# A change to a kernel

A Trainium2 kernel in Tile for eight cores. Each change is traced through the code before it is run; then its result is given, and at the end why.

## The inputs

From the reference program:

~~~python
kernel_name = 'mk_seq_preln_d1_jaxref_r8_9bf31f'
~~~

The reference program's inputs, by name, type and shape, before any split over the cores:

~~~text
L0_attn_hidden_states: bfloat16 [8, 512, 128]
L0_attn_Wq: bfloat16 [128, 512]
L0_attn_Wk: bfloat16 [128, 512]
L0_attn_Wv: bfloat16 [128, 512]
L0_attn_Wbeta: bfloat16 [128, 64]
L0_attn_Wtg: bfloat16 [128, 64]
L0_attn_mode_logits: bfloat16 [8, 8]
L0_attn_log_decay: bfloat16 [8, 8]
L0_attn_omega_log_scale: bfloat16 [8, 8]
L0_attn_Wg: bfloat16 [128, 512]
L0_attn_Wo: bfloat16 [512, 128]
L0_ffn_gate_w: bfloat16 [8, 128]
L0_ffn_w13_weight: bfloat16 [8, 512, 128]
L0_ffn_w2_weight: bfloat16 [8, 128, 256]
~~~

## The kernel

This version passes the check below.

~~~python
import math
from concourse import mybir
import concourse.bass as bass
from concourse.kernels.custom_comms.mesh import tile_mesh_allgather_device, tile_mesh_alltoall_device
F32 = mybir.dt.float32
BF = mybir.dt.bfloat16
I32 = mybir.dt.int32
ALU = mybir.AluOpType
AF = mybir.ActivationFunctionType
AX = mybir.AxisListType
R8 = ("core_a", "core_b", "hbm")
GROUPS = [list(range(8))]
def input_shard_spec():
    return {
        "L0_attn_Wq": (None, R8),
        "L0_attn_Wk": (None, R8),
        "L0_attn_Wv": (None, R8),
        "L0_attn_Wg": (None, R8),
        "L0_attn_Wbeta": (None, R8),
        "L0_attn_Wtg": (None, R8),
        "L0_attn_mode_logits": (R8, None),
        "L0_attn_log_decay": (R8, None),
        "L0_attn_omega_log_scale": (R8, None),
    }
def kernel(tc, ins, outs):
    nc = tc.nc
    class Engine:
        def __init__(self, eng):
            self.eng, self.pin = eng, False
        def __getattr__(self, name):
            call = getattr(self.eng, name)
            def made(*args, **kw):
                ins = call(*args, **kw)
                if self.pin:
                    tc.keep_in_program_order(ins)
                return ins
            return made
    V, A, P, T = Engine(nc.vector), Engine(nc.scalar), Engine(nc.gpsimd), Engine(nc.tensor)
    PE = T
    x_in = ins["L0_attn_hidden_states"]
    out = outs[0]
    from contextlib import ExitStack
    with tc.psum_pool(name="ps", bufs=2) as psp, ExitStack() as stack, ExitStack() as phase:
        keep = stack.enter_context(tc.sbuf_pool(name="keep", bufs=1))
        pools = {"c": phase.enter_context(tc.sbuf_pool(name="cst", bufs=1)),
                 "w": phase.enter_context(tc.sbuf_pool(name="wrk", bufs=2))}
        _nm = [0]
        def ct(shape, dt, name):
            return (keep if name in KEEP else pools['c']).tile(shape, dt, name=name)
        def wt(shape, dt, tag, bufs=2):
            _nm[0] += 1
            return pools['w'].tile(shape, dt, name="%s_%d" % (tag, _nm[0]), tag=tag, bufs=bufs)
        KEEP = ("mine", "eps5", "idf", "idb")
        PSB = {"a": 2, "b": 1, "c": 2, "d": 2, "e": 1}
        def pt(tag, dt=F32, cols=512):
            _nm[0] += 1
            return psp.tile([128, cols], dt, name="ps%s_%d" % (tag, _nm[0]), tag="ps" + tag, bufs=PSB[tag])
        def mm(o, l, r, start=True, stop=True):
            return PE.matmul(o, l, r, start=start, stop=stop, skip_group_check=True)
        xt = {}
        def load_x(c4):
            t = wt([128, 8, 128], BF, "xt")
            nc.sync.dma_start(out=t[:], in_=x_in[:, c4 * 128:(c4 + 1) * 128, :].rearrange("b t d -> t b d"))
            xt[c4] = t
        Wq = ct([128, 2, 64], BF, "Wq")
        Wk = ct([128, 2, 64], BF, "Wk")
        Wv = ct([128, 64], BF, "Wv")
        Wg = ct([128, 64], BF, "Wg")
        Wgt = ct([128, 16], BF, "Wgt")
        par = ct([128, 24], BF, "par")
        for j, n in enumerate(("mode_logits", "log_decay", "omega_log_scale")):
            nc.scalar.dma_start(out=par[:, j * 8:j * 8 + 8], in_=ins["L0_attn_" + n][0:1, :].to_broadcast([128, 8]))
        load_x(0)
        for w, n in ((Wq, "Wq"), (Wk, "Wk")):
            nc.sync.dma_start(out=w[:, 0, :], in_=ins["L0_attn_" + n][:, :])
            nc.sync.dma_start(out=w[:, 1, :], in_=ins["L0_attn_" + n][:, :])
        nc.sync.dma_start(out=Wv[:], in_=ins["L0_attn_Wv"][:, :])
        nc.sync.dma_start(out=Wg[:], in_=ins["L0_attn_Wg"][:, :])
        nc.scalar.dma_start(out=Wgt[:, 0:8], in_=ins["L0_attn_Wtg"][:, :])
        nc.scalar.dma_start(out=Wgt[:, 8:16], in_=ins["L0_attn_Wbeta"][:, :])
        load_x(1)
        eps6 = ct([128, 1], F32, "eps6")
        P.memset(eps6[:], 1e-6)
        eps5 = ct([128, 1], F32, "eps5")
        P.memset(eps5[:], 1e-5)
        pidx = ct([128, 1], I32, "pidx")
        for q in range(4):
            P.iota(pidx[32 * q:32 * q + 32], pattern=[[0, 1]], base=0, channel_multiplier=1)
        tpi = wt([128, 512], I32, "kg", 10)
        P.iota(tpi[:], pattern=[[1, 512]], base=0, channel_multiplier=0)
        idf = ct([128, 128], F32, "idf")
        P.memset(idf[:], 1.0)
        P.affine_select(out=idf[:], in_=idf[:], pattern=[[-1, 128]], compare_op=ALU.is_equal, fill=0.0, base=0, channel_multiplier=1)
        idb = ct([128, 128], BF, "idb")
        P.tensor_copy(idb[:], idf[:])
        tri = ct([128, 128], F32, "tri")
        P.memset(tri[:], 1.0)
        P.affine_select(out=tri[:], in_=tri[:], pattern=[[1, 128]], compare_op=ALU.is_ge, fill=0.0, base=0, channel_multiplier=-1)
        t4 = tri[:].rearrange("p (a b) -> p a b", a=4)
        P.affine_select(out=t4, in_=t4, pattern=[[-32, 4], [0, 32]], compare_op=ALU.is_ge, fill=0.0, base=0, channel_multiplier=1)
        P.affine_select(out=t4, in_=t4, pattern=[[32, 4], [0, 32]], compare_op=ALU.is_ge, fill=0.0, base=31, channel_multiplier=-1)
        ntri = ct([128, 128], F32, "ntri")
        P.tensor_scalar(ntri[:], tri[:], -1.0, None, op0=ALU.mult)
        perm = ct([128, 2, 2, 32], BF, "perm")
        id4 = idb[:].rearrange("p (a h b) -> p a h b", a=2, h=2)
        P.tensor_copy(perm[:, :, 0, :], id4[:, :, 1, :])
        P.tensor_scalar(perm[:, :, 1, :], id4[:, :, 0, :], -1.0, None, op0=ALU.mult)
        half = ct([128, 128], BF, "half")
        P.memset(half[:], 0.5)
        zer = ct([128, 128], BF, "zer")
        P.memset(zer[:], 0.0)
        selE = []
        for mp2 in range(2):
            s = ct([128, 128], BF, "selE%d" % mp2)[64:72]
            P.memset(s, 1.0)
            s2 = s.rearrange("p (a b) -> p a b", a=2)
            P.affine_select(out=s2, in_=s2, pattern=[[-2, 2], [0, 64]], compare_op=ALU.is_ge, fill=0.0, base=-4 * mp2, channel_multiplier=1)
            P.affine_select(out=s2, in_=s2, pattern=[[2, 2], [0, 64]], compare_op=ALU.is_ge, fill=0.0, base=1 + 4 * mp2, channel_multiplier=-1)
            selE.append(s)
        base = ct([128, 32], BF, "base")
        P.memset(base[:], 0.0)
        bm = base[96:128]
        P.affine_select(out=bm, in_=bm, pattern=[[1, 32]], compare_op=ALU.is_ge, fill=-30000.0, base=0, channel_multiplier=-1)
        RH = [ct([128, 16, 4, 32], BF, "RH%d" % i) for i in range(2)]
        for t in RH:
            for h in range(2):
                d = t[32 * h:32 * h + 32].rearrange("p q c t -> p q (c t)")
                V.tensor_copy(d, idb[32 * h:32 * h + 32, 32 * h:32 * h + 16].unsqueeze(2).to_broadcast([32, 16, 128]))
            V.tensor_copy(t[96:128].rearrange("p q c t -> p (q c) t"), base[96:128, :].unsqueeze(1).to_broadcast([32, 64, 32]))
        LA = ct([128, 16, 128], BF, "LA")
        P.memset(LA[0:64], 0.0)
        sg = ct([128, 128], BF, "sg")
        P.memset(sg[:], 0.0)
        g8 = sg[64:72]
        P.memset(g8, 1.0)
        s4 = g8.rearrange("p (a b) -> p a b", a=4)
        P.affine_select(out=s4, in_=s4, pattern=[[-2, 4], [0, 32]], compare_op=ALU.is_ge, fill=0.0, base=0, channel_multiplier=1)
        P.affine_select(out=s4, in_=s4, pattern=[[2, 4], [0, 32]], compare_op=ALU.is_ge, fill=0.0, base=1, channel_multiplier=-1)
        P.tensor_copy(sg[96:128].rearrange("p (a b) -> p a b", a=4), idb[96:128, 96:128].unsqueeze(1).to_broadcast([32, 4, 32]))
        V.tensor_copy(LA[64:128], sg[64:128].unsqueeze(1).to_broadcast([64, 16, 128]))
        for t in RH:
            V.memset(t[64:96], 0.0)
        RG = {}
        NB = 2
        kqI = []
        for i in range(NB):
            t = ct([128, 33, 64], BF, "kqI%d" % i)
            kqI.append(t)
        def fill_ident():
            for t in kqI:
                for h in range(2):
                    V.tensor_copy(t[64 * h:64 * h + 64, 32, :], idb[64 * h:64 * h + 64, 64 * h:64 * h + 64])
        A.preload_act_table_set("natural_log_exp_and_others")
        def ln_rows(src, dst, nt, order=None):
            st = wt([128, nt, 6], F32, "bst")
            mv = wt([128, nt, 2], F32, "bmv")
            for i in range(nt):
                V.bn_stats(st[:, i, :], src[:, i, :])
            for i in range(nt):
                V.bn_aggr(mv[:, i, :], st[:, i, :])
            with order or ExitStack():
                A.activation(mv[:, :, 1], mv[:, :, 1], AF.Ln, bias=eps5[:])
                A.activation(mv[:, :, 1], mv[:, :, 1], AF.Exp, scale=-0.5)
            for i in range(nt):
                V.tensor_scalar(dst[:, i, :], src[:, i, :], mv[:, i, 0:1], mv[:, i, 1:2], op0=ALU.subtract, op1=ALU.mult)
        def norm_x(c4, late=False):
            xn = wt([128, 8, 128], BF, "xn", 1)
            ln_rows(xt[c4], xn, 8, tc.issue_after(relog.ins) if late and c4 < 2 else None)
            return xn
        normed = {0: norm_x(0)}
        parf = ct([128, 24], F32, "parf")
        V.tensor_copy(parf[:], par[:])
        mx = ct([128, 1], F32, "mx")
        V.tensor_reduce(mx[:], parf[:, 0:8], axis=AX.X, op=ALU.max)
        we = ct([128, 8], F32, "we")
        V.tensor_scalar(we[:], parf[:, 0:8], mx[:], None, op0=ALU.subtract)
        A.activation(we[:], we[:], AF.Exp)
        wsum = ct([128, 1], F32, "wsum")
        V.tensor_reduce(wsum[:], we[:], axis=AX.X, op=ALU.add)
        V.reciprocal(wsum[:], wsum[:])
        V.tensor_scalar(we[:], we[:], wsum[:], 0.125, op0=ALU.mult, op1=ALU.mult)
        vsel = ct([128, 2, 4, 4, 32], BF, "vsel")
        for m in range(8):
            V.tensor_scalar(vsel[:, m // 4, :, m % 4, :], idb[:].rearrange("p (c t) -> p c t", c=4), we[:, m:m + 1], -1.0, op0=ALU.mult, op1=ALU.mult)
        lrho = ct([128, 8], F32, "lrho")
        lt = ct([128, 8], F32, "lt")
        A.activation(lt[:], parf[:, 8:16], AF.Abs)
        A.activation(lt[:], lt[:], AF.Exp, scale=-1.0)
        A.activation(lt[:], lt[:], AF.Ln, bias=1.0)
        V.tensor_scalar(lrho[:], parf[:, 8:16], -1.0, 0.0, op0=ALU.mult, op1=ALU.min)
        V.tensor_tensor(out=lrho[:], in0=lrho[:], in1=lt[:], op=ALU.subtract)
        pf = ct([128, 1], F32, "pf")
        V.tensor_copy(pf[:], pidx[:])
        V.tensor_scalar(pf[:], pf[:], -math.log(10000.0) / 32.0, None, op0=ALU.mult)
        freq = ct([128, 2, 2], F32, "freq")
        for h in range(2):
            sl = slice(64 * h, 64 * h + 64)
            V.tensor_copy(freq[sl], parf[sl, 16:24].rearrange("p (mq mp m2) -> p m2 mp mq", mq=2, mp=2)[:, h])
        A.activation(freq[:], freq[:], AF.Exp, bias=pf[:])
        V.tensor_scalar(freq[:], freq[:], 1.0 / (2.0 * math.pi), None, op0=ALU.mult)
        fr = freq[:].rearrange("p a b -> p (a b)")
        tpf = wt([128, 512], F32, "qg", 10)
        V.tensor_copy(tpf[:], tpi[:])
        cosk = ct([128, 4, 512], BF, "cosk")
        sink = ct([128, 4, 512], BF, "sink")
        MAGIC = 12582912.0
        M4 = [128, 4, 128]
        hs_ = []
        for c4 in range(4):
            ts = slice(c4 * 128, c4 * 128 + 128)
            u = wt(M4, F32, "kg", 10)
            E = V if c4 < 2 else P
            E.tensor_tensor(out=u[:], in0=tpf[:, ts].unsqueeze(1).to_broadcast(M4), in1=fr.unsqueeze(2).to_broadcast(M4), op=ALU.mult)
            n = wt(M4, F32, "qg", 10)
            E.tensor_scalar(n[:], u[:], MAGIC, MAGIC, op0=ALU.add, op1=ALU.subtract)
            E.tensor_tensor(out=u[:], in0=u[:], in1=n[:], op=ALU.subtract)
            h_ = wt(M4, F32, "Kd", 10)
            i1 = A.activation(h_[:], u[:], AF.Sin, scale=math.pi)
            if c4 == 0:
                tc.keep_in_program_order(i1)
            A.activation(sink[:, :, ts], u[:], AF.Sin, scale=2.0 * math.pi)
            hs_.append(h_)
        def trig_cos(c4):
            ts = slice(c4 * 128, c4 * 128 + 128)
            h_ = hs_[c4]
            V.tensor_tensor(out=h_[:], in0=h_[:], in1=h_[:], op=ALU.mult)
            V.tensor_scalar(cosk[:, :, ts], h_[:], -2.0, 1.0, op0=ALU.mult, op1=ALU.add)
        def trig_rest(i):
            trig_cos(i + 1)
        relog = A.preload_act_table_set("natural_log_exp_and_others")
        tc.keep_in_program_order(relog)
        trig_cos(0)
        Vn, gT = {}, {}
        mine = ct([64, 8, 512], BF, "mine")
        qk = {}
        from contextlib import nullcontext
        def after(c4):
            return tc.issue_after(relog.ins) if c4 < 2 else nullcontext()
        def project(c4):
            if c4 in normed:
                xn = normed.pop(c4)
            else:
                xn = wt([128, 8, 128], BF, "xn", 1)
                st = wt([128, 8, 6], F32, "bst")
                mv = wt([128, 8, 2], F32, "bmv")
                for i in range(8):
                    V.bn_stats(st[:, i, :], xt[c4][:, i, :])
                    if i == 3:
                        yield
                for i in range(8):
                    V.bn_aggr(mv[:, i, :], st[:, i, :])
                with after(c4):
                    A.activation(mv[:, :, 1], mv[:, :, 1], AF.Ln, bias=eps5[:])
                with after(c4):
                    A.activation(mv[:, :, 1], mv[:, :, 1], AF.Exp, scale=-0.5)
                yield
                for i in range(8):
                    V.tensor_scalar(xn[:, i, :], xt[c4][:, i, :], mv[:, i, 0:1], mv[:, i, 1:2], op0=ALU.subtract, op1=ALU.mult)
                    if i == 3:
                        yield
            yield
            xT = wt([128, 8, 128], BF, "xT", 1)
            tp = pt("a", BF, 1024)
            for b in range(8):
                T.transpose(tp[:, b * 128:(b + 1) * 128], xn[:, b, :], idb[:])
            A.copy(xT[:].rearrange("p b t -> p (b t)"), tp[:])
            yield
            zp = pt("a")
            for b in range(8):
                mm(zp[:, b * 16:b * 16 + 16], xT[:, b, :], Wgt[:])
            z = zp[:, 0:128]
            ls = wt([128, 128], F32, "ls")
            mn = wt([128, 128], F32, "mn")
            A.activation(ls[:], z, AF.Abs)
            with after(c4):
                A.activation(ls[:], ls[:], AF.Exp, scale=-1.0)
            with after(c4):
                A.activation(ls[:], ls[:], AF.Ln, bias=1.0)
            V.scalar_tensor_tensor(out=mn[:], in0=z, scalar=0.0, in1=ls[:], op0=ALU.min, op1=ALU.subtract)
            mv = mn[:].rearrange("p (b k mq m4) -> p k mq m4 b", b=8, k=2, mq=2)
            gl = wt([128, 2, 4, 2, 8], F32, "gl", 1)
            for mq in range(2):
                V.tensor_tensor(out=gl[:, 0, :, mq, :], in0=mv[:, 0, mq], in1=lrho[:, 4 * mq:4 * mq + 4].unsqueeze(2).to_broadcast([128, 4, 8]), op=ALU.add)
                V.tensor_copy(gl[:, 1, :, mq, :], mv[:, 1, mq])
            g2 = gl[:, 0].rearrange("p a b c -> p (a b c)")
            b2 = gl[:, 1].rearrange("p a b c -> p (a b c)")
            V.tensor_scalar(g2, g2, math.log(1e-6), None, op0=ALU.max)
            yield
            res = {}
            first = True
            for n, W in (("k", Wk), ("q", Wq)):
                kn = wt([128, 8, 128], BF, n + "n", 1)
                ksw = wt([128, 8, 128], BF, n + "sw", 1)
                knf = kn[:].rearrange("p b t -> p (b t)")
                kwf = ksw[:].rearrange("p b t -> p (b t)")
                res[n] = (kn, ksw)
                for h in range(2):
                    cs = slice(512 * h, 512 * h + 512)
                    p1 = pt("a")
                    mm(p1[:], W[:].rearrange("p a b -> p (a b)"), xT[:, 4 * h:4 * h + 4, :].rearrange("p b t -> p (b t)"))
                    sq = wt([128, 512], BF, "sq", 1)
                    A.activation(sq[:], p1[:], AF.Square)
                    yield
                    if first:
                        first = False
                        gp = pt("b")
                        mm(gp[0:64, 0:128], g2, tri[:])
                        mm(gp[0:64, 128:256], b2, idf[:], True, False)
                        mm(gp[0:64, 128:256], g2, ntri[:], False, True)
                        rh = RG[c4] = RH[c4 % 2]
                        hl = wt([64, 2, 256], BF, "hl")
                        A.copy(hl[:, 0, :], gp[0:64, 0:256])
                        V.tensor_tensor(out=hl[:, 1, :], in0=gp[0:64, 0:256], in1=hl[:, 0, :], op=ALU.subtract)
                        for sp in range(2):
                            for m4 in range(4):
                                r = 64 + m4 * 2 + sp
                                dq = (nc.sync, nc.scalar if c4 == 0 else nc.sync)[sp]
                                dq.dma_start(out=rh[r:r + 1].rearrange("p q c t -> p q (c t)"), in_=hl[16 * m4:16 * m4 + 16, sp, 0:128])
                                src = hl[16 * m4:16 * m4 + 16, sp, 128:256].rearrange("q (c t) -> q c t", c=4)
                                dst = LA[32 * sp:32 * sp + 16, c4 * 4:c4 * 4 + 4, 32 * m4:32 * m4 + 32]
                                dq.dma_start(out=dst, in_=src)
                        yield
                    p2 = pt("b")
                    mm(p2[:], half[:], sq[:])
                    rn = wt([128, 512], F32, "rn", 1)
                    with after(c4):
                        A.activation(rn[:], p2[:], AF.Ln, bias=eps6[:])
                    with after(c4):
                        A.activation(rn[:], rn[:], AF.Exp, scale=-0.5)
                    V.tensor_tensor(out=knf[:, cs], in0=p1[:], in1=rn[:], op=ALU.mult)
                    yield
                    p3 = pt("b")
                    mm(p3[:], perm[:].rearrange("p a h b -> p (a h b)"), knf[:, cs])
                    A.copy(kwf[:, cs], p3[:])
                    yield
            qk[c4] = res
            vp = pt("a")
            for b in range(8):
                mm(vp[:, b * 64:b * 64 + 64], xT[:, b, :], Wv[:])
            Vn[c4] = wt([128, 512], BF, "Vn", 4)
            A.copy(Vn[c4][:], vp[:])
            yield
            gq = pt("a")
            for h in range(2):
                mm(gq[64 * h:64 * h + 64, :], Wg[:], xT[:, 4 * h:4 * h + 4, :].rearrange("p b t -> p (b t)"))
            eg = wt([128, 512], F32, "eg", 1)
            A.activation(eg[:], gq[:], AF.Abs)
            with after(c4):
                A.activation(eg[:], eg[:], AF.Exp, scale=-1.0)
            with after(c4):
                A.activation(eg[:], eg[:], AF.Ln, bias=1.0)
            V.scalar_tensor_tensor(out=eg[:], in0=gq[:], scalar=0.0, in1=eg[:], op0=ALU.min, op1=ALU.subtract)
            yield
            gT[c4] = wt([128, 512], BF, "gT", 4)
            with after(c4):
                A.activation(gT[c4][:], eg[:], AF.Exp)
        B4 = [128, 4, 8, 32]
        chunk = {}
        group = {}
        def turn(c):
            c4, ci = c // 4, c % 4
            kq = kqI[c % NB]
            ts = slice(c * 32, c * 32 + 32)
            ab = {}
            for n in ("k", "q"):
                kn, ksw = qk[c4][n]
                a = wt(B4, BF, "ra")
                b_ = wt(B4, BF, "rb")
                kb = kn[:, :, ci * 32:ci * 32 + 32].unsqueeze(1).to_broadcast(B4)
                sb = ksw[:, :, ci * 32:ci * 32 + 32].unsqueeze(1).to_broadcast(B4)
                P.tensor_tensor(out=b_[:], in0=sb, in1=sink[:, :, ts].unsqueeze(2).to_broadcast(B4), op=ALU.mult)
                V.tensor_tensor(out=a[:], in0=kb, in1=cosk[:, :, ts].unsqueeze(2).to_broadcast(B4), op=ALU.mult)
                ab[n] = (a[:].rearrange("p m b t -> p (m b) t"), b_[:].rearrange("p m b t -> p (m b) t"))
                if n == "k":
                    yield
            V.tensor_tensor(out=kq[:, 0:32, 0:32], in0=ab["k"][0], in1=ab["k"][1], op=ALU.add)
            yield
            P.tensor_tensor(out=kq[:, 0:32, 32:64], in0=ab["q"][0], in1=ab["q"][1], op=ALU.add)
            yield
        def pairs(c):
            c4, ci, g = c // 4, c % 4, c // 2
            kq = kqI[c % NB]
            if c % 2 == 0:
                group[g] = (wt([128, 32, 32], BF, "M", 3), wt([128, 32, 32], BF, "PT", 5))
            M, PT = group[g]
            Eb = wt([128, 32, 32], BF, "Eb", 2)
            dp = pt("b")
            mm(dp[:], LA[:, c, :], RG[c4][:, :, ci, :])
            Dp = wt([128, 16, 32], BF, "Dp", 3)
            A.activation(Dp[:].rearrange("p a t -> p (a t)"), dp[:], AF.Exp)
            D31 = wt([128, 16, 2], BF, "D31")
            V.tensor_copy(D31[:], Dp[:, :, 31:32].to_broadcast([128, 16, 2]))
            yield
            Kd = wt([128, 16, 64], BF, "Kd", 10)
            KV = wt([128, 16, 128], BF, "KV", 1)
            kg = wt([128, 32, 32], BF, "kg", 10)
            qg = wt([128, 32, 32], BF, "qg", 10)
            gC = wt([128, 32], BF, "gC", 10)
            def decay(mp2):
                ep = pt("b")
                mm(ep[:], selE[mp2], RG[c4][64:72, :, ci, :])
                A.activation(Eb[:, mp2 * 16:mp2 * 16 + 16, :].rearrange("p a t -> p (a t)"), ep[:], AF.Exp)
            def products(qd):
                mq, bh = qd // 2, qd % 2
                kp = pt("a")
                k3 = kp[:].rearrange("p (a f) -> p a f", a=4)
                for bb in range(4):
                    for m4 in (0, 1, 2, 3):
                        m2, mp2 = m4 % 2, m4 // 2
                        pr = mp2 * 16 + mq * 8 + bh * 4 + bb
                        hs = slice(64 * m2, 64 * m2 + 64)
                        mm(k3[32 * m4:32 * m4 + 32, bb, :], kq[hs, pr, 0:32], kq[hs, pr:33:32 - pr, :])
                A.copy(KV[:, qd * 4:qd * 4 + 4, :].rearrange("p a f -> p (a f)"), kp[:])
            def scale():
                j = slice((c % 2) * 16, (c % 2) * 16 + 16)
                V.tensor_tensor(out=M[:, j, :], in0=KV[:, :, 0:32], in1=Dp[:], op=ALU.mult)
                V.tensor_tensor(out=PT[:, j, :], in0=KV[:, :, 32:64], in1=Dp[:], op=ALU.mult)
                V.tensor_tensor(out=Kd[:].rearrange("p a (f w) -> p a f w", w=2), in0=KV[:, :, 64:128].rearrange("p a (f w) -> p a f w", w=2),
                                in1=D31[:].unsqueeze(2).to_broadcast([128, 16, 32, 2]), op=ALU.mult)
            products(0)
            yield
            decay(0)
            yield
            products(1)
            yield
            decay(1)
            yield
            products(2)
            yield
            products(3)
            V.tensor_tensor(out=kg[:], in0=kq[:, 0:32, 0:32], in1=Eb[:], op=ALU.mult)
            V.tensor_tensor(out=qg[:], in0=kq[:, 0:32, 32:64], in1=Eb[:], op=ALU.mult)
            V.tensor_copy(gC[:], Eb[:, :, 31])
            yield
            scale()
            chunk[c] = dict(kg=kg, qg=qg, gC=gC, Kd=Kd, PT=PT)
            yield
        def solve(c4):
            NA = wt([128, 32, 32, 2], BF, "NA", 1)
            for w in range(2):
                V.transpose(NA[:, :, :, w], group[2 * c4 + w][0][:].rearrange("p j t -> p t j"))
            X = wt([128, 32, 32, 2], BF, "X", 1)
            V.tensor_scalar(X[:], NA[:], -1.0, None, op0=ALU.mult)
            V.memset(X[:].rearrange("p t s w -> p (t s) w")[:, 0:1024:33, :], 1.0)
            for s in range(1, 31):
                nt = 31 - s
                shp = [128, nt, s, 2]
                tmp = wt([128, 512], BF, "xtmp", 2)
                tv = tmp[:, 0:nt * s * 2].rearrange("p (a b w) -> p a b w", a=nt, w=2)
                V.tensor_tensor(out=tv, in0=NA[:, s + 1:, s:s + 1, :].to_broadcast(shp),
                                in1=X[:, s:s + 1, 0:s, :].to_broadcast(shp), op=ALU.mult)
                V.tensor_tensor(out=X[:, s + 1:, 0:s, :], in0=X[:, s + 1:, 0:s, :], in1=tv, op=ALU.subtract)
            for w in range(2):
                XT = wt([128, 32, 32], BF, "XT", 4)
                V.transpose(XT[:].rearrange("p j t -> p t j"), X[:, :, :, w])
                for k in range(2):
                    chunk[c4 * 4 + 2 * w + k]["XT"] = XT
            yield
        state = [None, None]
        psO = [None]
        owed = []
        def step(c):
            ch = chunk[c]
            c4, ci = c // 4, c % 4
            old = list(state)
            live = old[0] is not None
            rs, us, Sg = [None] * 2, [None] * 2, [None] * 2
            for mq in range(2):
                S = old[mq]
                rp = pt("c")
                r3 = rp[:].rearrange("p (b d) -> p b d", b=8)
                mm(rp[:], vsel[:, mq, ci].rearrange("p a t -> p (a t)"), Vn[c4][:], True, not live)
                if live:
                    for b in range(8):
                        for m4 in range(4):
                            m2, mp2 = m4 % 2, m4 // 2
                            hs = slice(64 * m2, 64 * m2 + 64)
                            mm(r3[32 * m4:32 * m4 + 32, b, :], ch["kg"][hs, mp2 * 16 + mq * 8 + b, :], S[hs, mp2 * 8 + b, :], False, True)
                rs[mq] = wt([128, 8, 64], BF, "r")
                A.activation(rs[mq][:].rearrange("p b d -> p (b d)"), rp[:], AF.Copy, scale=-1.0)
                yield
            while owed:
                owed.pop()()
            if ci == 0:
                psO[0] = pt("e")
                mm(psO[0][:], zer[:], vsel[:, 0].rearrange("p c a t -> p (c a t)"), True, False)
            o3 = psO[0][:].rearrange("p (b t) -> p b t", b=4)
            for mq in range(2):
                S = old[mq]
                if live:
                    Sg[mq] = wt([128, 16, 64], BF, "Sg%d" % mq, 1)
                    for mp2 in range(2):
                        o = mp2 * 16 + mq * 8
                        P.tensor_tensor(out=Sg[mq][:, mp2 * 8:mp2 * 8 + 8, :], in0=S[:, mp2 * 8:mp2 * 8 + 8, :], in1=ch["gC"][:, o:o + 8].unsqueeze(2).to_broadcast([128, 8, 64]), op=ALU.mult)
                up = pt("c")
                u3 = up[:].rearrange("p (b d) -> p b d", b=8)
                j0 = (ci % 2) * 16 + mq * 8
                for b in range(8):
                    for m4 in range(4):
                        qs = slice(32 * m4, 32 * m4 + 32)
                        mm(u3[qs, b, :], ch["XT"][qs, j0 + b, :], rs[mq][qs, b, :])
                us[mq] = wt([128, 8, 64], BF, "u", 3)
                A.copy(us[mq][:].rearrange("p b d -> p (b d)"), up[:])
                yield
            for mq in range(2):
                u = us[mq]
                Sn = state[mq] = wt([128, 16, 64], BF, "S%d" % mq)
                for mp2 in range(2):
                    sp = pt("d")
                    s3 = sp[:].rearrange("p (b d) -> p b d", b=8)
                    if live:
                        mm(sp[:], idb[:], Sg[mq][:, mp2 * 8:mp2 * 8 + 8, :].rearrange("p b d -> p (b d)"), True, False)
                    for b in range(8):
                        for m2 in range(2):
                            m4 = mp2 * 2 + m2
                            qs = slice(32 * m4, 32 * m4 + 32)
                            mm(s3[64 * m2:64 * m2 + 64, b, :], ch["Kd"][qs, mq * 8 + b, :], u[qs, b, :], not live, True)
                    A.copy(Sn[:, mp2 * 8:mp2 * 8 + 8, :].rearrange("p b d -> p (b d)"), sp[:])
                yield
            def output():
                for mq in range(2):
                    j0 = (ci % 2) * 16 + mq * 8
                    for b in range(8):
                        bh, bb = b // 4, b % 4
                        oo = o3[64 * bh:64 * bh + 64, bb, ci * 32:ci * 32 + 32]
                        mm(oo, us[mq][:, b, :], ch["PT"][:, j0 + b, :], False, True)
                        if live:
                            for mp2 in range(2):
                                mm(oo, old[mq][:, mp2 * 8 + b, :], ch["qg"][:, mp2 * 16 + mq * 8 + b, :], False, True)
                if ci == 3:
                    for bh in range(2):
                        hs = slice(64 * bh, 64 * bh + 64)
                        V.tensor_tensor(out=mine[:, 4 * bh:4 * bh + 4, c4 * 128:c4 * 128 + 128], in0=o3[hs], in1=gT[c4][hs, :].rearrange("p (b t) -> p b t", b=4), op=ALU.mult)
            if c == 15:
                output()
            else:
                owed.append(output)
        def run(*gens):
            for gen in gens:
                for _ in gen:
                    pass
        run(project(0))
        fill_ident()
        for c in range(4):
            run(turn(c), pairs(c))
            if c == 1:
                trig_rest(0)
        run(solve(0), project(1))
        load_x(2)
        load_x(3)
        trig_rest(1)
        for c in range(4, 7):
            run(turn(c), pairs(c))
        trig_rest(2)
        for c in range(16):
            run(step(c))
            if c == 0:
                run(turn(7), pairs(7), solve(1), project(2))
            elif c < 9:
                run(turn(c + 7), pairs(c + 7))
                if c % 4 == 0:
                    run(solve(c // 4 + 1))
                    if c == 4:
                        run(project(3))
        for e in (V, A, P, T):
            e.pin = False
        phase.close()
        pools["c"] = stack.enter_context(tc.sbuf_pool(name="cst2", bufs=1))
        pools["w"] = stack.enter_context(tc.sbuf_pool(name="wrk2", bufs=2))
        every = ct([64, 8, 512], BF, "every")
        Wo = ct([64, 8, 128], BF, "Wo")
        nc.sync.dma_start(out=Wo[:], in_=ins["L0_attn_Wo"].rearrange("(h d) n -> d h n", d=64))
        w13s = ct([128, 32, 128], BF, "w13s")
        nc.sync.dma_start(out=w13s[:], in_=ins["L0_ffn_w13_weight"].rearrange("e (k p) d -> p (e k) d", p=128))
        w2s = ct([128, 8, 256], BF, "w2s")
        nc.sync.dma_start(out=w2s[:], in_=ins["L0_ffn_w2_weight"].rearrange("e p i -> p e i"))
        gws = ct([8, 128], BF, "gws")
        nc.sync.dma_start(out=gws[:], in_=ins["L0_ffn_gate_w"][:, :])
        w13T = ct([128, 32, 128], BF, "w13T")
        for g in range(4):
            tp = pt("d", BF, 1024)
            for i in range(8):
                PE.transpose(tp[:, i * 128:i * 128 + 128], w13s[:, g * 8 + i, :], idb[:])
            A.copy(w13T[:, g * 8:g * 8 + 8, :].rearrange("p a b -> p (a b)"), tp[:])
        w2T = ct([128, 8, 2, 128], BF, "w2T")
        for g in range(2):
            tp = pt("d", BF, 1024)
            for i in range(8):
                e = g * 4 + i // 2
                PE.transpose(tp[:, i * 128:i * 128 + 128], w2s[:, e, (i % 2) * 128:(i % 2) * 128 + 128], idb[:])
            A.copy(w2T[:, g * 4:g * 4 + 4].rearrange("p a k b -> p (a k b)"), tp[:])
        gwT = ct([128, 8], F32, "gwT")
        tp = pt("d", BF, 1024)
        PE.transpose(tp[:, 0:8], gws[:], idb[0:8, 0:8])
        V.tensor_copy(gwT[:], tp[:, 0:8])
        pid = nc.sync.partition_id()
        xo = ct([128, 4, 128], BF, "xo")
        nc.sync.dma_start(out=xo[:], in_=x_in[bass.ds(pid, 1), :, :].rearrange("o (n p) d -> p (o n) d", p=128))
        tile_mesh_alltoall_device(tc, every[:], mine[:], "R p S c -> S p R c", replica_groups=GROUPS)
        ap_ = pt("c")
        for n in range(4):
            for h in range(8):
                mm(ap_[:, n * 128:n * 128 + 128], every[:, h, n * 128:n * 128 + 128], Wo[:, h, :], h == 0, h == 7)
        x1 = ct([128, 4, 128], F32, "x1")
        V.tensor_tensor(out=x1[:].rearrange("p a b -> p (a b)"), in0=ap_[:], in1=xo[:].rearrange("p a b -> p (a b)"), op=ALU.add)
        xn2 = ct([128, 4, 128], F32, "xn2")
        ln_rows(x1, xn2, 4)
        tp2 = pt("d")
        for n in range(4):
            PE.transpose(tp2[:, n * 128:n * 128 + 128], xn2[:, n, :], idf[:])
        x2f = ct([128, 512], F32, "x2f")
        V.tensor_copy(x2f[:], tp2[:])
        x2b = ct([128, 512], BF, "x2b")
        A.copy(x2b[:], tp2[:])
        lp = pt("a")
        for n in range(4):
            mm(lp[:, n * 8:n * 8 + 8], x2f[:, n * 128:n * 128 + 128], gwT[:])
        l3 = lp[:, 0:32].rearrange("p (n e) -> p n e", n=4)
        mx4 = ct([128, 4], F32, "mx4")
        V.tensor_reduce(mx4[:], l3, axis=AX.X, op=ALU.max)
        sc = ct([128, 4, 8], F32, "sc")
        V.tensor_tensor(out=sc[:], in0=l3, in1=mx4[:].unsqueeze(2).to_broadcast([128, 4, 8]), op=ALU.subtract)
        A.activation(sc[:], sc[:], AF.Exp)
        V.tensor_reduce(mx4[:], sc[:], axis=AX.X, op=ALU.add)
        V.reciprocal(mx4[:], mx4[:])
        V.tensor_tensor(out=sc[:], in0=sc[:], in1=mx4[:].unsqueeze(2).to_broadcast([128, 4, 8]), op=ALU.mult)
        def rank_below(src, E, k, name):
            lo = ct([128, E, E], F32, name + "lo")
            P.memset(lo[:], 1.0)
            P.affine_select(out=lo[:], in_=lo[:], pattern=[[1, E], [-1, E]], compare_op=ALU.is_gt, fill=0.0, base=0, channel_multiplier=0)
            sh = [128, 4, E, E]
            a = src.unsqueeze(2).to_broadcast(sh)
            b = src.unsqueeze(3).to_broadcast(sh)
            gt = ct(sh, F32, name + "gt")
            eq = ct(sh, F32, name + "eq")
            for n in range(4):
                V.tensor_tensor(out=gt[:, n], in0=a[:, n], in1=b[:, n], op=ALU.is_gt)
                V.tensor_tensor(out=eq[:, n], in0=a[:, n], in1=b[:, n], op=ALU.is_equal)
                V.tensor_tensor(out=eq[:, n], in0=eq[:, n], in1=lo[:], op=ALU.mult)
            V.tensor_tensor(out=gt[:], in0=gt[:], in1=eq[:], op=ALU.add)
            rk = ct([128, 4, E], F32, name + "rk")
            V.tensor_reduce(rk[:], gt[:], axis=AX.X, op=ALU.add)
            V.tensor_scalar(rk[:], rk[:], k - 0.5, None, op0=ALU.is_lt)
            return rk
        gs = ct([128, 4, 4], F32, "gs")
        V.tensor_reduce(gs[:], sc[:].rearrange("p n (g e) -> p n g e", g=4), axis=AX.X, op=ALU.max)
        gm = rank_below(gs[:], 4, 2, "gr")
        V.tensor_tensor(out=sc[:].rearrange("p n (g e) -> p (n g) e", g=4), in0=sc[:].rearrange("p n (g e) -> p (n g) e", g=4),
                        in1=gm[:].rearrange("p n g -> p (n g)").unsqueeze(2).to_broadcast([128, 16, 2]), op=ALU.mult)
        em = rank_below(sc[:], 8, 2, "er")
        V.tensor_tensor(out=sc[:], in0=sc[:], in1=em[:], op=ALU.mult)
        V.tensor_reduce(mx4[:], sc[:], axis=AX.X, op=ALU.add)
        V.reciprocal(mx4[:], mx4[:])
        cb = ct([128, 4, 8], BF, "cb")
        V.tensor_tensor(out=cb[:], in0=sc[:], in1=mx4[:].unsqueeze(2).to_broadcast([128, 4, 8]), op=ALU.mult)
        act = ct([128, 8, 2, 512], BF, "act")
        for e in range(8):
            cp = pt("d")
            for n in range(4):
                mm(cp[:, n * 128:n * 128 + 128], cb[:, n, e:e + 1].to_broadcast([128, 128]), idb[:])
            xe = wt([128, 512], BF, "xe")
            V.tensor_tensor(out=xe[:], in0=cp[:], in1=x2b[:], op=ALU.mult)
            for k in range(2):
                gp = pt("a")
                mm(gp[:], w13T[:, e * 4 + k, :], x2b[:])
                sg = wt([128, 512], BF, "sg")
                A.activation(sg[:], gp[:], AF.Silu)
                upp = pt("c")
                mm(upp[:], w13T[:, e * 4 + 2 + k, :], xe[:])
                V.tensor_tensor(out=act[:, e, k, :], in0=upp[:], in1=sg[:], op=ALU.mult)
        yp = pt("b")
        for n in range(4):
            for e in range(8):
                for k in range(2):
                    mm(yp[:, n * 128:n * 128 + 128], act[:, e, k, n * 128:n * 128 + 128], w2T[:, e, k, :], e == 0 and k == 0, e == 7 and k == 1)
        yo = ct([128, 512], BF, "yo")
        V.tensor_tensor(out=yo[:], in0=yp[:], in1=x1[:].rearrange("p a b -> p (a b)"), op=ALU.add)
        yall = ct([128, 8, 512], BF, "yall")
        tile_mesh_allgather_device(tc, yall[:], yo[:], "R p c -> S p R c", replica_groups=GROUPS)
        for r in range(8):
            eng = nc.sync if r % 2 == 0 else nc.scalar
            eng.dma_start(out=out[r].rearrange("(n p) d -> p n d", p=128), in_=yall[:, r, :].rearrange("p (n d) -> p n d", n=4))
~~~

## The check

Each version is built for the chip and then run in the instruction-level simulator with its race detector on. The run must end, and the outputs must be finite and agree with the reference within bounds. A version can fail by a data race, a semaphore race, a deadlock, NaN or inf, wrong values, a read of memory that it has not written, or a refusal by the build. The simulator fills memory that was never written with NaN and refuses most reads of bytes that still belong to an earlier tile. Tile gives a tile its slot at its first write; tiles of one tag take their slots in the order in which the code first writes them, while other ready work may be reordered; a deadlock over slots is found when the kernel is built.

## Change 1, to the kernel above

~~~diff
--- before.py
+++ after.py
@@ -59,7 +59,7 @@
             return PE.matmul(o, l, r, start=start, stop=stop, skip_group_check=True)
         xt = {}
         def load_x(c4):
-            t = wt([128, 8, 128], BF, "xt")
+            t = wt([128, 8, 128], BF, "xt", 1)
             nc.sync.dma_start(out=t[:], in_=x_in[:, c4 * 128:(c4 + 1) * 128, :].rearrange("b t d -> t b d"))
             xt[c4] = t
         Wq = ct([128, 2, 64], BF, "Wq")
@@ -289,7 +289,7 @@
             res = {}
             first = True
             for n, W in (("k", Wk), ("q", Wq)):
-                kn = wt([128, 8, 128], BF, n + "n", 1)
+                kn = wt([128, 8, 128], BF, n + "n", 2)
                 ksw = wt([128, 8, 128], BF, n + "sw", 1)
                 knf = kn[:].rearrange("p b t -> p (b t)")
                 kwf = ksw[:].rearrange("p b t -> p (b t)")
@@ -368,20 +368,21 @@
                 b_ = wt(B4, BF, "rb")
                 kb = kn[:, :, ci * 32:ci * 32 + 32].unsqueeze(1).to_broadcast(B4)
                 sb = ksw[:, :, ci * 32:ci * 32 + 32].unsqueeze(1).to_broadcast(B4)
-                P.tensor_tensor(out=b_[:], in0=sb, in1=sink[:, :, ts].unsqueeze(2).to_broadcast(B4), op=ALU.mult)
+                E = P if c < 4 else V
+                E.tensor_tensor(out=b_[:], in0=sb, in1=sink[:, :, ts].unsqueeze(2).to_broadcast(B4), op=ALU.mult)
                 V.tensor_tensor(out=a[:], in0=kb, in1=cosk[:, :, ts].unsqueeze(2).to_broadcast(B4), op=ALU.mult)
                 ab[n] = (a[:].rearrange("p m b t -> p (m b) t"), b_[:].rearrange("p m b t -> p (m b) t"))
                 if n == "k":
                     yield
             V.tensor_tensor(out=kq[:, 0:32, 0:32], in0=ab["k"][0], in1=ab["k"][1], op=ALU.add)
             yield
-            P.tensor_tensor(out=kq[:, 0:32, 32:64], in0=ab["q"][0], in1=ab["q"][1], op=ALU.add)
+            E.tensor_tensor(out=kq[:, 0:32, 32:64], in0=ab["q"][0], in1=ab["q"][1], op=ALU.add)
             yield
         def pairs(c):
             c4, ci, g = c // 4, c % 4, c // 2
             kq = kqI[c % NB]
             if c % 2 == 0:
-                group[g] = (wt([128, 32, 32], BF, "M", 3), wt([128, 32, 32], BF, "PT", 5))
+                group[g] = (wt([128, 32, 32], BF, "M", 2), wt([128, 32, 32], BF, "PT", 5))
             M, PT = group[g]
             Eb = wt([128, 32, 32], BF, "Eb", 2)
             dp = pt("b")
@@ -395,7 +396,7 @@
             KV = wt([128, 16, 128], BF, "KV", 1)
             kg = wt([128, 32, 32], BF, "kg", 10)
             qg = wt([128, 32, 32], BF, "qg", 10)
-            gC = wt([128, 32], BF, "gC", 10)
+            gC = wt([128, 2, 2, 8, 2], BF, "gC", 10)
             def decay(mp2):
                 ep = pt("b")
                 mm(ep[:], selE[mp2], RG[c4][64:72, :, ci, :])
@@ -430,12 +431,13 @@
             products(3)
             V.tensor_tensor(out=kg[:], in0=kq[:, 0:32, 0:32], in1=Eb[:], op=ALU.mult)
             V.tensor_tensor(out=qg[:], in0=kq[:, 0:32, 32:64], in1=Eb[:], op=ALU.mult)
-            V.tensor_copy(gC[:], Eb[:, :, 31])
+            for mq in range(2):
+                V.tensor_copy(gC[:, mq], Eb[:].rearrange("p (a q b) t -> p q a b t", a=2, q=2)[:, mq, :, :, 31:32].to_broadcast([128, 2, 8, 2]))
             yield
             scale()
             chunk[c] = dict(kg=kg, qg=qg, gC=gC, Kd=Kd, PT=PT)
             yield
-        def solve(c4):
+        def solve(c4, E):
             NA = wt([128, 32, 32, 2], BF, "NA", 1)
             for w in range(2):
                 V.transpose(NA[:, :, :, w], group[2 * c4 + w][0][:].rearrange("p j t -> p t j"))
@@ -445,11 +447,11 @@
             for s in range(1, 31):
                 nt = 31 - s
                 shp = [128, nt, s, 2]
-                tmp = wt([128, 512], BF, "xtmp", 2)
+                tmp = wt([128, 512], BF, "xtmp", 1)
                 tv = tmp[:, 0:nt * s * 2].rearrange("p (a b w) -> p a b w", a=nt, w=2)
-                V.tensor_tensor(out=tv, in0=NA[:, s + 1:, s:s + 1, :].to_broadcast(shp),
+                E.tensor_tensor(out=tv, in0=NA[:, s + 1:, s:s + 1, :].to_broadcast(shp),
                                 in1=X[:, s:s + 1, 0:s, :].to_broadcast(shp), op=ALU.mult)
-                V.tensor_tensor(out=X[:, s + 1:, 0:s, :], in0=X[:, s + 1:, 0:s, :], in1=tv, op=ALU.subtract)
+                E.tensor_tensor(out=X[:, s + 1:, 0:s, :], in0=X[:, s + 1:, 0:s, :], in1=tv, op=ALU.subtract)
             for w in range(2):
                 XT = wt([128, 32, 32], BF, "XT", 4)
                 V.transpose(XT[:].rearrange("p j t -> p t j"), X[:, :, :, w])
@@ -489,9 +491,8 @@
                 S = old[mq]
                 if live:
                     Sg[mq] = wt([128, 16, 64], BF, "Sg%d" % mq, 1)
-                    for mp2 in range(2):
-                        o = mp2 * 16 + mq * 8
-                        P.tensor_tensor(out=Sg[mq][:, mp2 * 8:mp2 * 8 + 8, :], in0=S[:, mp2 * 8:mp2 * 8 + 8, :], in1=ch["gC"][:, o:o + 8].unsqueeze(2).to_broadcast([128, 8, 64]), op=ALU.mult)
+                    V.tensor_tensor(out=Sg[mq][:].rearrange("p a (f w) -> p a f w", w=2), in0=S[:].rearrange("p a (f w) -> p a f w", w=2),
+                                    in1=ch["gC"][:, mq].rearrange("p a b w -> p (a b) w").unsqueeze(2).to_broadcast([128, 16, 32, 2]), op=ALU.mult)
                 up = pt("c")
                 u3 = up[:].rearrange("p (b d) -> p b d", b=8)
                 j0 = (ci % 2) * 16 + mq * 8
@@ -545,7 +546,7 @@
             run(turn(c), pairs(c))
             if c == 1:
                 trig_rest(0)
-        run(solve(0), project(1))
+        run(solve(0, V), project(1))
         load_x(2)
         load_x(3)
         trig_rest(1)
@@ -555,11 +556,11 @@
         for c in range(16):
             run(step(c))
             if c == 0:
-                run(turn(7), pairs(7), solve(1), project(2))
+                run(turn(7), pairs(7), solve(1, P), project(2))
             elif c < 9:
                 run(turn(c + 7), pairs(c + 7))
                 if c % 4 == 0:
-                    run(solve(c // 4 + 1))
+                    run(solve(c // 4 + 1, (V, P)[c // 4 % 2 == 0]))
                     if c == 4:
                         run(project(3))
         for e in (V, A, P, T):
~~~

### Trace

**1. Hunks, in order.**
- `load_x`: tag "xt" drops from 2 slots to 1 (2048 B per partition each).
- `project`: tags "kn" and "qn" go from 1 slot to 2 (2048 B each).
- `turn`: the sine product and the q add run on `E`, which is P for c<4 and V otherwise.
- `pairs`: tag "M" drops from 3 slots to 2 (2048 B each). gC becomes [128,2,2,8,2], 128 B instead of 64 B, in 10 slots, written by two copies.
- `solve`: takes an engine `E`; "xtmp" drops from 2 slots to 1 (1024 B).
- `step`: Sg is one V instruction per mq instead of two P instructions.
- Callers: `solve(0, V)`, `solve(1, P)`, and `(V, P)[c // 4 % 2 == 0]` later.

**2. Space.** Changes per partition: xt −2048, kn and qn +4096, M −2048, xtmp −1024, gC +640. The sum is −384 B. All of these are in the "wrk" pool, and the passing kernel's total is not exceeded.

**3. xt with one slot: can the loads lock?** `load_x(0)` takes the slot. `load_x(1)` is written before any reader of xt[0] appears, so its DMA must wait for the release, which follows the `bn_stats` and `tensor_scalar` reads in `norm_x(0)`. Do those reads need anything behind the blocked DMA? They need xt[0], eps5 (P memset), and bst, bmv and xn slots that are all fresh. Everything on sync before `load_x(1)` is xt[0] and weights; Wgt and par are on scalar. The next sync DMAs after it are the rh and LA rows of `project(0)`, which `norm_x(0)` does not read. The wait therefore ends, even if sync issues strictly in order.

**4. xt, later trips.** `load_x(2)` stands after `run(solve(0, V), project(1))`, and `project(1)` holds the last read of xt[1]. That read comes after relog, through `after(c4)`, and relog has no tie to xt. `load_x(3)` comes next and waits for the reads of xt[2] in `project(2)`, run at c==0 of the step loop. On V ahead of those reads stand pairs(4..6), step(0), turn(7), pairs(7) and solve(1). Pairs 4..7 need RG[1] and LA rows, whose sync DMAs were issued in `project(1)`, before `load_x(2)`. The rh DMAs of `project(2)` sit behind `load_x(3)` on sync, but they follow the normalisation rather than feed it. No cycle closes; project(3) at c==4 finds xt[3].

**5. kn and qn with two slots.** More slots only loosen waits. ksw stays at 1: project(2) runs after turn(7), the last reader of qk[1], and project(3) after turn(11), the last reader of qk[2].

**6. M with two slots.** How many groups are alive at once? g=0 and 1 are written by pairs(0..3), then solve(0) transposes both into NA. g=2 and 3 come from pairs(4..7); solve(1) follows pairs(7) at c==0. g=4 and 5 come from pairs(8..11) at c=1..4, and solve(2) follows at c==4. g=6 and 7 come from pairs(12..15) at c=5..8, and solve(3) follows at c==8. Two live groups are the most, and each third first write stands behind the solve that frees a slot. The M part is read nowhere else: `chunk` keeps only PT.

**7. turn on V.** `E` is bound on the first pass of the n loop and still set at the q add. For c=4, `b_`, `sb` and the sink broadcast have shape [128,4,8,32], the same form as the cosine product that V already runs, all SBUF and starting at partition 0. No V hang arises from differing quadrants. The rb tag still has two slots: k's is released by the k add, q's by the q add. kq halves 0:32 and 32:64 are both written before `products` reads them; Tile makes the semaphores.

**8. gC indices.** Eb is indexed by pr = mp2·16 + mq·8 + b. The view `"p (a q b) t -> p q a b t", a=2, q=2` gives b=8, with a=mp2 and q=mq. `[:, mq, :, :, 31:32]` has shape [128,2,8,1], broadcast to [128,2,8,2], equal to `gC[:, mq]`. For mq=1, a=1, b=3 the source is pair 27, which is 16+8+3. The two copies cover mq 0 and 1, so all 32 pairs are written, twice each along w.

**9. Sg on V.** The output is [128,16,32,2] over Sg; S has the same view. in1 is `gC[:, mq]` merged to [128,16,2], then [128,16,1,2] broadcast over f. Entry a = mp2·8+b matches S[:, mp2*8+b]. The old code multiplied S[mp2*8+b] by gC[mp2*16+mq*8+b]: the same factor. The whole Sg is written before the idb matmuls read either half. Sg keeps one slot per mq; its next write waits for the PE reads of the previous chunk, which need nothing from that write.

**10. solve on P: legal and ordered?** The operands are bf16 in SBUF; GpSimd cannot reach PSUM, and none is used. Shapes: s=1 gives [128,30,1,2], s=15 gives [128,16,15,2], or 480 elements of 512, s=30 gives [128,1,30,2]. The largest is s=15 or 16 with 480, so `tmp` holds every trip. The Trainium skill warns that the Q7 cores are not ordered against each other in consecutive Pool instructions; here each instruction works on the same 128 partitions with no move across, and Tile adds its waits. The subtract writes exactly its in0 view, with no shifted overlap.

**11. xtmp, NA and X with one slot.** Trip s+1 writes tmp after trip s's subtract, its only reader, and that subtract precedes it in code. X is first written by V (`tensor_scalar` and the diagonal `memset`), then handed to P, then back to V for the XT transposes: tracked dependencies. Could solve(2) on V start while solve(1) on P runs? NA and X have one slot each, so its first transposes wait. solve(1)'s P chain needs only NA and X, both ready, so V cannot be waited on in return.

**12. Engine picks and XT.** At c=4, 1 % 2 == 0 is false, so V; at c=8, 2 % 2 == 0 is true, so P. solve(1) gives XT for chunks 4..7, before step(4). solve(3) gives chunks 12..15, before step(12); its two XT slots were freed by step 7.

**13. Weighing.** Each narrowed tag has its releasing reads ahead of, or independent of, the blocked write, and the new views keep the arithmetic. The riskiest access is the one-slot `load_x(1)`, written before xt[0] is read; `normed = {0: norm_x(0)}`, which needs nothing from behind that DMA, closes it. No fault was found; the forecast is a pass.

Verdict before the run: it passes the check (chance of passing: 88 in 100).

### Result

The version passed the check.

## Why change 1 passed

A near version was refused by the build:

~~~text
ValueError: Not enough space for pool "wrk" with 165.375 kb per partition, max_allocated=0 in MemoryType.SB. There was 165.03125 kb per partition left
Pool allocated at kernel.py:56
~~~

From that version to this one:

~~~diff
--- before.py
+++ after.py
@@ -448,5 +448,5 @@
                 nt = 31 - s
                 shp = [128, nt, s, 2]
-                tmp = wt([128, 512], BF, "xtmp", 2)
+                tmp = wt([128, 512], BF, "xtmp", 1)
                 tv = tmp[:, 0:nt * s * 2].rearrange("p (a b w) -> p a b w", a=nt, w=2)
                 E.tensor_tensor(out=tv, in0=NA[:, s + 1:, s:s + 1, :].to_broadcast(shp),
~~~

The place closest to breaking is the space of pool "wrk". In bytes per partition, the change frees 2048 ("xt" from 2 slots to 1), 2048 (`"M", 2`) and 1024 (`"xtmp", 1`). It spends 4096 (`n + "n", 2` for kn and qn) and 640 (ten gC slots, 64 to 128 bytes each). The net is −384.

The near version differs only in `tmp = wt([128, 512], BF, "xtmp", 2)`. Its message gives a need of 165.375 kb with 165.03125 kb left, so it is over by 352 bytes. One slot less is 1 kb: the need becomes 164.375 kb, with 672 bytes spare. From the same figures, the kernel before the change needed 164.75 kb, 288 bytes under the limit. Without the xtmp cut the change adds 640 bytes and does not fit. The limit is the message's; the tile sizes are the code's.

The single slot is safe because the subtract that reads `tv` stands in the same trip, before the next `tmp` is written, and on the same engine `E`; Tile tracks that dependency. Two slots for "M" are enough too: at most two groups await their `solve`.

On a chip. No chip run of this version is shown, and a pass in the simulator leaves that open.

The trace in hindsight. The forecast was right. Step 2 decided it: its −384 is correct, and the near version's figures agree with it. Step 13 then named the one-slot `load_x(1)` as riskiest, which no run tests alone; the run of the near version points to space.

Step 11 is false where it says the P chain of solve(1) "needs only NA and X": it also needs the one "xtmp" slot for each of its 30 trips. Its earlier sentence on trip order, with solve(1)'s tiles written in code before those of solve(2), keeps the conclusion. Step 4 is false in counting step(0) among the work on V: with `live` false, step(0) issues nothing there, and its conclusion does not need it.

The pass settles that the build finds no deadlock over the slots of "xt", "M" and "xtmp", and that the gC indexing in steps 8 and 9 gives values within bounds.

To carry over. When a change trades slots between tags of a nearly full pool, sum every tag's change in bytes: here the single "xtmp" slot turns +640 into −384. Then check that the last reader of each narrowed tag stands before the next write of its slot or, as with `load_x(1)` and `norm_x(0)`, needs nothing that waits for that write.
